# A change to a kernel

A Trainium2 kernel in raw Bass. Each change is traced through the code before it is run; then its result is given, and at the end why.

## The inputs

The reference program's inputs, by name, type and shape:

~~~text
x: float32 [8, 512, 32, 32]
L0_conv_norm_w: float32 [512]
L0_conv_norm_b: float32 [512]
L0_conv_qkv_w: float32 [1536, 512]
L0_conv_qkv_b: float32 [1536]
L0_conv_proj_w: float32 [512, 512]
L0_conv_proj_b: float32 [512]
L1_conv_gn_w: float32 [512]
L1_conv_gn_b: float32 [512]
L1_conv_proj_w: float32 [1536, 512]
L1_conv_proj_b: float32 [1536]
L1_conv_out_w: float32 [512, 512]
L1_conv_out_b: float32 [512]
~~~

## The kernel

This version passes the check below. Parts that the changes do not touch are left out, as marked.

~~~python
from contextlib import ExitStack
import concourse.bass as bass
import concourse.mybir as mybir
F32 = mybir.dt.float32
F32R = mybir.dt.float32r
ALU = mybir.AluOpType
ACT = mybir.ActivationFunctionType
AX = mybir.AxisListType
C, T = 512, 1024
HEADS, D = 8, 64
P = 128
KT = C // P
JT = T // P
NH = 512
HALVES = T // NH
PAIRS = HEADS // 2
# ... lines 17 to 19 left out
GAMMA, BETA = 0, 4
AHEAD = 11
OWN = 17
BV, BO = 9, 13
STACK = [0, 2, 0, 1, 0, 2, 0, 1]
QK1, QK2, QK3, QK0, WV0, WV1, WO0, WO1 = range(8)
CHUNKS = 8
SLOT = [0, 1, 2, 0, 1, 2, 0, 1]
CHUNK_ROW = {QK0: 0, QK1: 1, QK2: 2, QK3: 3, WV0: 4, WV1: 5, WO0: 6, WO1: 7}
QK_CHUNK = [QK0, QK1, QK2, QK3]
PRO_CHUNKS = [QK0, WV0, WV1]
PRO = len(PRO_CHUNKS)
DRAINED_BY = {"q": "dve", "k": "dve", "max": "dve", "mrow": "act", "den": "act",
              "gm": "dve", "gv": "dve", "v": "act", "out": "dve"}
FOR_ACT, FOR_DVE = ("q", "k", "mrow", "den", "v"), ("max", "gm", "gv", "out")
def qk_items(pair):
    return [(kind, pair, n) for kind in "qk" for n in range(HALVES)]
def max_items(head):
    return [("max", head, i) for i in range(JT * HALVES)]
def spread(items, counts):
    out, at = [], 0
    for c in counts:
        out.append(items[at:at + c])
# ... lines 43 to 53 stand in the diff
        if h > 0:
            steps[h][1].append(("den", h - 1, 0))
        if last and h == HEADS - 1:
            continue
        if h % 2:
            qk = qk_items((h + 1) // 2)
            steps[h][0] += qk[:2]
            steps[h][1] += qk[2:]
# ... lines 62 to 79 left out
    items = []
    for kt in range(KT):
# ... lines 82 to 84 left out
def drained(items, who):
    return sum(DRAINED_BY[k] == who for k, _, _ in items)
def per_unit(items, kinds):
    return sum(k in kinds for k, _, _ in items)
class Count:
    def __init__(self, first, each):
        self.first, self.each = first, each
    def after(self, u, n):
        return u * self.each + (self.first + n)
def build(nc, x, weights, params, state, units, images):
    loop_items, pro_items = unit_items(False), prologue_items()
    assert len(loop_items) % 2 == 0 and len(pro_items) % 2 == 0
    DRAINED = {who: Count(drained(pro_items, who), drained(loop_items, who)) for who in ("dve", "act")}
    FILLED = {who: Count(per_unit(pro_items, kinds), per_unit(loop_items, kinds))
              for who, kinds in (("act", FOR_ACT), ("dve", FOR_DVE))}
    QKS = Count(4, 16)
    STEPS = Count(0, HEADS * JT)
    ADDS = Count(0, 3 * HEADS)
    HEADC = Count(0, HEADS)
    MAXC = Count(1, HEADS)
# ... lines 105 to 111 stand in the diff
    def sb(name, shape, dt=F32):
        return ctx.enter_context(nc.sbuf_tensor(name, shape, dt))
    def pb(name, shape):
        return ctx.enter_context(nc.psum_tensor(name, shape, F32))
    def sem(name):
        return ctx.enter_context(nc.semaphore(name))
    with ctx:
        x_tile = [sb(f"x_tile{i}", [P, T]) for i in range(2)]
        h_hi = sb("h_hi", [P, KT, T], F32R)
        h_lo = sb("h_lo", [P, KT, T], F32R)
        v_sb = sb("v_sb", [P, JT, C])
        w_stage = [sb(f"w_stage{i}", [P, 1024]) for i in range(2)]
        w_hi = sb("w_hi", [P, 3, 1024], F32R)
        w_lo = sb("w_lo", [P, 3, 1024], F32R)
        q_hh = [sb(f"q_hh{i}", [P, T], F32R) for i in range(3)]
        q_lm = [sb(f"q_lm{i}", [D + 1, T], F32R) for i in range(3)]
        k_hl = [sb(f"k_hl{i}", [P, T], F32R) for i in range(3)]
        k_h1 = [sb(f"k_h1{i}", [D + 1, T], F32R) for i in range(3)]
        probs = [sb(f"probs{i}", [P, T]) for i in range(4)]
        sum_dve = sb("sum_dve", [P, T])
        sum_pool = sb("sum_pool", [P, T])
        dens = sb("dens", [P, NH])
# ... lines 134 to 140 stand in the diff
        ident_r = sb("ident_r", [P, P], F32R)
        group_avg = sb("group_avg", [P, P])
        ones = sb("ones", [P, D])
        mx = sb("mx", [P, JT, HALVES])
        mcol = sb("mcol", [P, JT], F32R)
        stats = sb("stats", [P, HALVES, 6])
        meanvar = sb("meanvar", [P, 2])
        gmean = [sb(f"gmean{i}", [P, 1]) for i in range(2)]
# ... lines 149 to 158 stand in the diff
        x_loaded = [sem(f"x_loaded{i}") for i in range(2)]
        w_loaded = [sem(f"w_loaded{i}") for i in range(2)]
        resid_loaded = [sem(f"resid_loaded{i}") for i in range(3)]
        ahead_loaded = sem("ahead_loaded")
        own_loaded = sem("own_loaded")
        stored = [sem(f"stored{i}") for i in range(3)]
        filled = {"act": sem("filled_for_act"), "dve": sem("filled_for_dve")}
        scores_made = sem("scores_made")
# ... lines 167 to 195 stand in the diff
            n = 2 if chunk in (WV0, WV1) else 4
            return (w_hi[:, SLOT[chunk], :].rearrange("p (k c) -> p k c", k=n),
                    w_lo[:, SLOT[chunk], :].rearrange("p (k c) -> p k c", k=n))
        def qk_params(kind, pair):
# ... lines 200 to 205 stand in the diff
                    body(u, False)
            body(units - 1, True)
        @block.sync
        def _(sp):
            def load_chunk(n, nth, row, first):
                if not first:
                    sp.wait_ge(w_split, nth)
                sp.dma_start(w_stage[n][:, :], row).then_inc(w_loaded[n], 16)
            sp.dma_start(ahead[:, :], params[0, :, 0:AHEAD]).then_inc(ahead_loaded, 16)
            for kt in range(2):
                sp.dma_start(x_tile[kt][:, :], x[0, kt * P:(kt + 1) * P, :]).then_inc(x_loaded[kt], 16)
            for n in range(2):
                load_chunk((n + 1) % 2, n, weights[0, CHUNK_ROW[PRO_CHUNKS[n]]], True)
            for kt in range(2, KT):
                sp.wait_ge(h_made, kt - 1)
                sp.dma_start(x_tile[kt % 2][:, :], x[0, kt * P:(kt + 1) * P, :]).then_inc(x_loaded[kt % 2], 16)
            load_chunk(1, 1, weights[0, CHUNK_ROW[PRO_CHUNKS[2]]], False)
            for b in range(images):
                sp.dma_start(state[b], x[b]).then_inc(stored[b % 3], 16)
            def unit(u, last):
                def held(value):
                    return value if isinstance(value, int) else sp.snap(value)
                layer, here, made = held(u // images), held(u + 0), held(u + images)
                if not last:
# ... lines 230 to 247 stand in the diff
                chunk(QK3)
                if not last:
                    chunk(QK0)
                    for b in range(3):
                        sp.wait_ge(stored[b], earlier[b])
                    sp.dma_start(ahead[:, :], params[after, :, 0:AHEAD]).then_inc(ahead_loaded, 16)
                    sp.wait_ge(h_made, gn_done[0])
                    x_load(0)
# ... lines 256 to 291 stand in the diff
            nc.gpsimd.memset(ident[:, :], 0.0).then_inc(masks, 1)
            nc.gpsimd.memset(group_avg[:, :], 1.0 / GROUP).then_inc(masks, 1)
            nc.gpsimd.memset(ones[:, :], 1.0).then_inc(consts_pool, 1)
            nc.gpsimd.memset(minus_half[:, :], -0.5).then_inc(consts_pool, 1)
            pool.wait_ge(masks, 2)
            nc.gpsimd.affine_select(out=ident[:, :], in_=ident[:, :], compare_op=ALU.not_equal, fill=1.0,
                                    base=0, pattern=[[-1, P]], channel_multiplier=1).then_inc(consts_pool, 1)
            by_group = group_avg[:, :].rearrange("p (g c) -> p g c", c=GROUP)
            nc.gpsimd.affine_select(out=by_group, in_=by_group, compare_op=ALU.is_ge, fill=0.0, base=0,
                                    pattern=[[-GROUP, P // GROUP], [0, GROUP]], channel_multiplier=1).then_inc(masks, 1)
            pool.wait_ge(masks, 3)
# ... lines 303 to 338 stand in the diff
                        upto = items[:items.index(("den", h - 1, 0)) + 1]
                        pool.wait_ge(filled["act"], FILLED["act"].after(u, per_unit(upto, FOR_ACT)))
                    if k > 0:
                        pool.wait_ge(adds_pool, ADDS.after(u, 3 * h + k))
# ... lines 343 to 366 stand in the diff
            def filled_of(kinds_items, item):
                upto = kinds_items[:kinds_items.index(item) + 1]
                return per_unit(upto, FOR_ACT)
            def qk_hi(item, bank, heads, col, par):
                kind, _, n = item
                for half, s in enumerate(heads):
                    rows = slice(half * D, (half + 1) * D)
                    src, bias = work[bank][rows, :], par[rows, col:col + 1]
                    cols = slice(n * NH, (n + 1) * NH)
                    if kind == "q":
                        outs = (q_hh[s][0:D, cols], q_hh[s][D:P, cols])
                    else:
                        outs = (k_hl[s][0:D, cols], k_h1[s][0:D, cols])
# ... lines 380 to 383 left out
            def mrow(item, bank, s):
                n = item[2]
                nc.scalar.activation(q_lm[s][D:D + 1, n * NH:(n + 1) * NH], work[bank][0:1, :], ACT.Copy,
                                     scale=-1.0).then_inc(act_drained, 1)
            def take(items, item, at):
                kind, a, n = item
                bank = items.index(item) % 2
                act.wait_ge(filled["act"], at(filled_of(items, item)))
                if kind in "qk":
                    pair = a % PAIRS
                    par, col = qk_params(kind, pair)
                    qk_hi(item, bank, (STACK[2 * pair], STACK[2 * pair + 1]), col, par)
                elif kind == "mrow":
                    mrow(item, bank, STACK[a % HEADS])
                elif kind == "den":
# ... lines 399 to 417 stand in the diff
                        act.wait_ge(values_used, STEPS.after(u, h * JT + j - 3))
                        mine = adds_pool if j % 2 else adds_dve
                        need = {4: 3 * h + 1, 5: 3 * h + 1, 0: 3 * h - 1, 1: 3 * h - 1, 2: 3 * h, 3: 3 * h}.get(j)
                        if need is not None:
                            act.wait_ge(mine, ADDS.after(u, need))
                    nc.scalar.activation(probs[j % 4][:, :], s_ps[j % 2][:, :], ACT.Exp, scale=SCALE).then_inc(exps_done, 1)
                for h in range(HEADS):
                    if h == 1:
                        act.wait_ge(own_loaded, Count(0, 16).after(u, 16))
                    if h == HEADS - 1 and not last:
                        act.wait_ge(ahead_loaded, Count(16, 16).after(u, 16))
                    for j in range(JT):
                        if j < JT - 1:
                            exp(h, j)
                        for item in steps[h][j]:
                            if item[0] in ("q", "k", "mrow", "den"):
# ... lines 434 to 441 stand in the diff
                    if item == ("v", 1, 0):
# ... lines 443 to 448 stand in the diff
            v = nc.vector
            def filled_of(items, item):
                upto = items[:items.index(item) + 1]
                return per_unit(upto, FOR_DVE)
            def qks_of(items, item):
                upto = items[:items.index(item) + 1]
                return per_unit(upto, ("q", "k"))
            def qk_lo(item, bank, heads, col, par):
                kind, _, n = item
                cols = slice(n * NH, (n + 1) * NH)
                for half, s in enumerate(heads):
                    rows = slice(half * D, (half + 1) * D)
# ... lines 461 to 468 left out
            def gn_stats(kt, nth_load, nth):
                dve.wait_ge(x_loaded[kt % 2], nth_load)
                for n in range(HALVES):
                    v.bn_stats(stats[:, n, :], x_tile[kt % 2][:, n * NH:(n + 1) * NH]).then_inc(stats_parts, 1)
                dve.wait_ge(stats_parts, 2 * nth + 2)
                v.memset(pace[:, :], 0.0)
                v.bn_aggr(meanvar[:, :], stats[:, :, :]).then_inc(stats_made, 1)
            def gn_mean(kt, bank, nth):
                v.tensor_tensor(spread_sq[:, :], meanvar[:, 0:1], work[bank][:, 0:1], ALU.subtract).then_inc(spread_steps, 1)
                v.tensor_copy(gmean[kt % 2][:, :], work[bank][:, 0:1]).then_inc(dve_drained, 1)
                dve.wait_ge(spread_steps, 2 * nth + 1)
                v.tensor_tensor(spread_sq[:, :], spread_sq[:, :], spread_sq[:, :], ALU.mult).then_inc(spread_steps, 1)
                dve.wait_ge(spread_steps, 2 * nth + 2)
                v.tensor_tensor(spread_sq[:, :], spread_sq[:, :], meanvar[:, 1:2], ALU.add).then_inc(spread_made, 1)
# ... lines 483 to 500 stand in the diff
                ins.then_inc(dve_drained, 1)
            def maxima(drained_to, nth):
                dve.wait_ge(dve_drained, drained_to)
                v.tensor_tensor(mcol[:, :], mx[:, :, 0], mx[:, :, 1], ALU.max).then_inc(maxima_made, 1)
            def take(items, item, at, u):
                kind, a, n = item
                bank = items.index(item) % 2
                upto = drained(items[:items.index(item) + 1], "dve")
                if kind in "qk":
                    pair = a % PAIRS
                    par, col = qk_params(kind, pair)
                    dve.wait_ge(hi_made, at("qk", qks_of(items, item)))
                    qk_lo(item, bank, (STACK[2 * pair], STACK[2 * pair + 1]), col, par)
                    return
                dve.wait_ge(filled["dve"], at("filled", filled_of(items, item)))
                if kind == "max":
                    maximum(item, bank, None)
                    if n == JT * HALVES - 1:
                        maxima(at("drained", upto), None)
                elif kind == "gm":
                    gn_mean(a, bank, at("gn", a))
# ... lines 522 to 531 stand in the diff
                return n
            for s in range(3):
                v.memset(k_h1[s][D:D + 1, :].bitcast(F32), 1.0).then_inc(consts_dve, 1)
            dve.wait_ge(consts_pool, 4)
            v.tensor_copy(ident_r[:, :], ident[:, :]).then_inc(consts_dve, 1)
            dve.wait_ge(ahead_loaded, 16)
            for kt in range(KT):
# ... lines 539 to 545 stand in the diff
            def unit(u, last):
                items, steps = unit_items(last), unit_steps(last)
                def at(what, n):
                    return {"qk": QKS, "filled": FILLED["dve"], "drained": DRAINED["dve"], "gn": GN}[what].after(u, n)
                def add(h, k):
# ... lines 551 to 553 left out
                    dve.wait_ge(exps_done, STEPS.after(u, h * JT + j + 1))
                    first = probs[0] if k == 0 else sum_dve
                    v.tensor_tensor(sum_dve[:, :], first[:, :], probs[j % 4][:, :], ALU.add).then_inc(adds_dve, 1)
                def reciprocal(h, piece):
                    if piece == 0:
                        upto = items[:items.index(("den", h, 0)) + 1]
                        dve.wait_ge(act_drained, DRAINED["act"].after(u, drained(upto, "act")))
                    cols = slice(piece * P, (piece + 1) * P)
# ... lines 562 to 579 stand in the diff
                    if h == 5 and not last:
                        dve.wait_ge(ahead_loaded, Count(16, 16).after(u, 16))
                    for j in range(JT):
# ... lines 583 to 607 stand in the diff
            over_units(dve, unit)
        @block.tensor
        def _(pe):
# ... lines 611 to 617 left out
            def fill(items, item, prior, u):
                kind, a, n = item
                pos = items.index(item)
                bank = work[pos % 2]
                if pos < 2:
                    if prior is not None:
                        pe.wait_ge(dve_drained, prior("dve", 0))
                        pe.wait_ge(act_drained, prior("act", 0))
                else:
                    who = DRAINED_BY[items[pos - 2][0]]
                    upto = drained(items[:pos - 1], who)
                    pe.wait_ge(dve_drained if who == "dve" else act_drained, upto if prior is None else prior(who, upto))
                if kind in "qk":
# ... lines 631 to 636 stand in the diff
                elif kind == "max":
                    s = STACK[a % HEADS]
                    t, half = divmod(n, HALVES)
                    mm(bank[:, :], q_hh[s][0:D, t * P:(t + 1) * P], k_hl[s][0:D, half * NH:(half + 1) * NH],
                       start=True, stop=True).then_inc(filled["dve"], 1)
                elif kind == "mrow":
                    for t in range(JT // HALVES):
                        last = mm(bank[0:1, t * P:(t + 1) * P], mcol[:, n * 4 + t:n * 4 + t + 1], ident_r[:, :],
                                  start=True, stop=True)
                    last.then_inc(filled["act"], 1)
                elif kind == "den":
                    for half in range(HALVES):
                        out, cols = bank[half * D:(half + 1) * D, :], slice(half * NH, (half + 1) * NH)
# ... lines 650 to 656 left out
                elif kind == "v":
# ... lines 658 to 662 left out
                    last.then_inc(filled["act"], 1)
                elif kind == "out":
                    wh, wl = w_tiles(WO0 if a < 2 else WO1)
                    cols = slice(a % 2 * P, (a % 2 + 1) * P)
# ... lines 667 to 669 left out
                    last.then_inc(filled["dve"], 1)
            pe.wait_ge(consts_pool, 4)
            pe.wait_ge(consts_dve, 4)
            for item in pro_items:
                kind, a, n = item
                if kind == "gm":
                    pe.wait_ge(stats_made, a + 1)
# ... lines 677 to 683 stand in the diff
                elif kind == "mrow" and n == 0:
                    pe.wait_ge(maxima_made, 1)
                fill(pro_items, item, None, 0)
            def unit(u, last):
                items, steps = unit_items(last), unit_steps(last)
                def prior(who, n):
                    return DRAINED[who].after(u, n)
                def scores(h, j):
# ... lines 692 to 694 left out
                    if j == 0:
                        at = prologue_or(items, h)
                        pe.wait_ge(act_drained, DRAINED["act"].after(u, at))
# ... lines 698 to 705 left out
                def values(h, j):
                    pe.wait_ge(exps_done, STEPS.after(u, h * JT + j + 1))
                    if j == 0 and h >= 2:
                        pe.wait_ge(o_normed, HEADC.after(u, h - 1))
                    for half in range(HALVES):
                        done = mm(o_ps[h % 2][half * D:(half + 1) * D, :], v_sb[:, j, h * D:(h + 1) * D],
                                  probs[j % 4][:, half * NH:(half + 1) * NH], start=(j == 0), stop=(j == JT - 1))
                    done.then_inc(values_used, 1)
                def ready(item):
                    kind, a, n = item
                    if kind == "gm":
                        pe.wait_ge(stats_made, GN.after(u, a + 1))
                    elif kind == "gv":
                        pe.wait_ge(spread_made, GN.after(u, a + 1))
# ... lines 720 to 727 stand in the diff
                    elif kind == "mrow" and n == 0:
                        pe.wait_ge(maxima_made, MAXC.after(u, a))
                    elif kind == "den":
                        pe.wait_ge(adds_dve, ADDS.after(u, 3 * a + 3))
                        pe.wait_ge(adds_pool, ADDS.after(u, 3 * a + 3))
                    elif kind == "v" and a == 0:
                        pe.wait_ge(w_split, CHUNKC.after(u, WV1 + 1))
# ... lines 735 to 762 stand in the diff
                return drained(items[:items.index(("mrow", h, HALVES - 1)) + 1], "act")
            over_units(pe, unit)
_WEIGHTS = ("L0_conv_qkv_w", "L0_conv_proj_w", "L1_conv_proj_w", "L1_conv_out_w")
def lay_out(inputs):
# ... lines 767 to 775 left out
    weights = np.zeros((2, 8, P, 1024), np.float32)
    params = np.zeros((2, P, AHEAD + OWN), np.float32)
    for n, (gamma, beta, wqkv, bqkv, wo, bo) in enumerate(layers):
# ... lines 779 to 803 left out
    weights, params = lay_out(inputs)
# ... lines 805 to 807 left out
    state = nc.dram_tensor("state", (3 * images, C, T), F32, kind="ExternalOutput").ap()
# ... lines 809 to 811 left out
~~~

## The check

Each version is built for the chip and then run in the instruction-level simulator with its race detector on. The run must end, and the outputs must be finite and agree with the reference within bounds. A version can fail by a data race, a semaphore race, a deadlock, NaN or inf, wrong values, a read of memory that it has not written, or a refusal by the build. The simulator fills memory that was never written with NaN and refuses most reads of bytes that still belong to an earlier tile. The race detector takes semaphore waits and drains, with what follows from them, as order. Queue order serves between TensorE's matmuls and transposes, except in the row-tile case below; on another engine it does not order a compute instruction's write after an earlier compute instruction's read, whatever the distance. It also counts as data races, when nothing orders them, two engines on one PSUM bank and 32-partition quadrant, reads included; two matmuls from different row tiles of one tiling mode into one bank and quadrant; and two Pool instructions in which different Q7 cores both read or both write the same 16 partitions, the cores being counted from each operand's start partition. A wait on an engine's compute instruction covers its earlier compute instructions. Most reads of SBUF or PSUM bytes last written under another tensor's name are refused, padding included.

## Change 1, to the kernel above

~~~diff
--- before.py
+++ after.py
@@ -43,11 +43,16 @@
         at += c
     assert at == len(items)
     return out
-STATS_AT = {(4, 4): 0, (4, 6): 1, (5, 6): 2, (6, 0): 3}
+STATS_AT = {(4, 4): 0, (4, 6): 1, (5, 7): 2, (6, 1): 3}
 GROUP_AT = {(4, 5): [("gm", 0)], (4, 7): [("gv", 0), ("gm", 1)], (5, 1): [("gv", 1)],
-            (5, 7): [("gm", 2)], (6, 1): [("gv", 2), ("gm", 3)], (6, 3): [("gv", 3)]}
-APPLY_AT = {(5, 2): 0, (5, 3): 1, (6, 2): 2, (6, 4): 3}
-RSTD_AT = {(4, 2): [0], (5, 0): [1], (6, 0): [2, 3]}
+            (6, 0): [("gm", 2)], (6, 2): [("gv", 2), ("gm", 3)], (6, 4): [("gv", 3)]}
+GAIN_AT = {(5, 1): 0, (5, 3): 1, (6, 4): 2, (6, 6): 3}
+APPLY_AT = {(5, 2): 0, (5, 4): 1, (6, 5): 2, (6, 7): 3}
+RSTD_AT = {(4, 2): [0], (5, 0): [1], (6, 0): [2], (6, 1): [3]}
+H_LOW_AT = {(5, 0): 0, (5, 1): 1, (6, 2): 2, (7, 0): 3}
+SPLIT_AT = {0: QK1, 1: QK2, 2: QK3, 3: QK0, 4: WV0, 6: WV1, 7: WO0}
+SPLIT_AT_LAST = {0: QK1, 1: QK2, 2: QK3, 4: WO0, 6: WO1}
+SPLIT_STEP = 2
 def unit_steps(last):
     steps = [[[] for _ in range(JT)] for _ in range(HEADS)]
     for h in range(HEADS):
@@ -101,11 +106,12 @@
     STEPS = Count(0, HEADS * JT)
     ADDS = Count(0, 3 * HEADS)
     HEADC = Count(0, HEADS)
+    PAIRC = Count(0, PAIRS)
     MAXC = Count(1, HEADS)
     MROWS = Count(2, 2 * HEADS)
     CHUNKC = Count(PRO, CHUNKS)
     GN = Count(KT, KT)
-    RESIDS = [Count(0, 16 * len(range(b, KT * HALVES, 3))) for b in range(3)]
+    RESIDS = [Count(0, 16 * len(range(b, KT, 3))) for b in range(3)]
     STORES = [Count(16 * len(range(b, images, 3)), RESIDS[b].each) for b in range(3)]
     assert images >= 3
     ctx = ExitStack()
@@ -134,7 +140,7 @@
         o_nat = sb("o_nat", [P, T])
         o_hi = sb("o_hi", [P, PAIRS, T], F32R)
         o_lo = sb("o_lo", [P, PAIRS, T], F32R)
-        resid = [sb(f"resid{i}", [P, NH]) for i in range(3)]
+        resid = [*x_tile, sb("resid", [P, T])]
         ahead = sb("ahead", [P, AHEAD])
         own = sb("own", [P, OWN])
         ident = sb("ident", [P, P])
@@ -149,10 +155,10 @@
         spread_sq = sb("spread_sq", [P, 1])
         veps = [sb(f"veps{i}", [P, 1]) for i in range(2)]
         rstd = [sb(f"rstd{i}", [P, 1]) for i in range(2)]
-        gain = sb("gain", [P, 1])
+        gain = [sb(f"gain{i}", [P, 1]) for i in range(2)]
+        shift = [sb(f"shift{i}", [P, 1]) for i in range(2)]
         minus_half = sb("minus_half", [P, 1])
         pace = sb("pace", [P, 1])
-        pool_pace = sb("pool_pace", [P, 1])
         s_ps = [pb(f"s_ps{i}", [P, T]) for i in range(2)]
         work = [pb(f"work{i}", [P, NH]) for i in range(2)]
         o_ps = [pb(f"o_ps{i}", [P, NH]) for i in range(2)]
@@ -167,29 +173,29 @@
         values_used = sem("values_used")
         act_drained = sem("act_drained")
         hi_made = sem("hi_made")
+        w_hi_made = sem("w_hi_made")
+        applied = sem("applied")
         exps_done = sem("exps_done")
         o_hi_made = sem("o_hi_made")
         dve_drained = sem("dve_drained")
-        gn_scaled = sem("gn_scaled")
-        h_hi_made = sem("h_hi_made")
+        shifts_made = sem("shifts_made")
         consts_dve = sem("consts_dve")
         adds_dve = sem("adds_dve")
         maxima_made = sem("maxima_made")
         recips_made = sem("recips_made")
         o_normed = sem("o_normed")
-        o_lo_made = sem("o_lo_made")
         mx_parts = sem("mx_parts")
         stats_parts = sem("stats_parts")
         spread_steps = sem("spread_steps")
         gains_made = sem("gains_made")
         stats_made = sem("stats_made")
         spread_made = sem("spread_made")
-        h_made = sem("h_made")
         consts_pool = sem("consts_pool")
         masks = sem("masks")
         adds_pool = sem("adds_pool")
-        w_hi_made = sem("w_hi_made")
         w_split = sem("w_split")
+        h_made = sem("h_made")
+        o_lo_made = sem("o_lo_made")
         rstd_made = sem("rstd_made")
         block = ctx.enter_context(nc.Block())
         def w_tiles(chunk):
@@ -200,6 +206,8 @@
             if pair == 0:
                 return ahead, 8 + (kind == "k")
             return own, 3 * (pair - 1) + (kind == "k")
+        def chunk_place(i, last):
+            return QK3 + 1 + i - WO0 if last and i >= WO0 else i
         def over_units(eng, body):
             if units > 1:
                 with eng.Fori(0, units - 1) as u:
@@ -230,62 +238,60 @@
                     after, nxt = held((u + 1) // images), held(u + 1)
                 items = unit_items(last)
                 splits = [held(CHUNKC.after(u, i - 1)) for i in range(CHUNKS if not last else QK3 + 3)]
-                gn_done = [held(GN.after(u, k)) for k in range(3)] if not last else []
-                outs = [held(DRAINED["dve"].after(u, drained(items[:items.index(("out", m, n)) + 1], "dve")))
-                        for m in range(KT) for n in range(HALVES)]
-                stores = [held(STORES[i % 3].after(u, 16 * (i // 3 + 1))) for i in range(KT * HALVES)]
+                gn_done = {k: held(GN.after(u, k)) for k in (0, 1, 2, KT)} if not last else {}
+                outs = [held(DRAINED["dve"].after(u, drained(items[:items.index(("out", m, HALVES - 1)) + 1], "dve")))
+                        for m in range(KT)]
+                stores = [held(STORES[m % 3].after(u, 16 * (m // 3 + 1))) for m in range(KT if last else KT - 3)]
                 earlier = [held(STORES[b].after(u, 0)) for b in range(3)]
                 def chunk(i):
                     of = after if i in (QK0, WV0, WV1) else layer
                     load_chunk(i % 2, splits[i], weights[of, CHUNK_ROW[i]], False)
                 def x_load(kt):
                     sp.dma_start(x_tile[kt % 2][:, :], state[nxt, kt * P:(kt + 1) * P, :]).then_inc(x_loaded[kt % 2], 16)
-                def rows(m, n):
-                    return (slice(m * P, (m + 1) * P), slice(n * NH, (n + 1) * NH))
+                def rows(m):
+                    return slice(m * P, (m + 1) * P)
                 chunk(QK1)
                 sp.dma_start(own[:, :], params[layer, :, AHEAD:]).then_inc(own_loaded, 16)
                 chunk(QK2)
                 chunk(QK3)
                 if not last:
                     chunk(QK0)
-                    for b in range(3):
-                        sp.wait_ge(stored[b], earlier[b])
+                    sp.wait_ge(stored[0], earlier[0])
+                    sp.wait_ge(stored[1], earlier[1])
                     sp.dma_start(ahead[:, :], params[after, :, 0:AHEAD]).then_inc(ahead_loaded, 16)
+                    sp.wait_ge(stored[2], earlier[2])
                     sp.wait_ge(h_made, gn_done[0])
                     x_load(0)
                     x_load(1)
                     chunk(WV0)
                     chunk(WV1)
+                    chunk(WO0)
                     sp.wait_ge(h_made, gn_done[1])
                     x_load(2)
                     sp.wait_ge(h_made, gn_done[2])
                     x_load(3)
-                    chunk(WO0)
                     chunk(WO1)
+                    sp.wait_ge(h_made, gn_done[KT])
                 else:
-                    for n, i in enumerate((WO0, WO1)):
-                        sp.wait_ge(w_split, splits[QK3 + 1 + n])
-                        sp.dma_start(w_stage[(QK3 + 1 + n) % 2][:, :], weights[layer, CHUNK_ROW[i]]).then_inc(
-                            w_loaded[(QK3 + 1 + n) % 2], 16)
-                def load(i):
-                    if i >= 3:
-                        sp.wait_ge(stored[i % 3], stores[i - 3])
-                    r, c = rows(*divmod(i, HALVES))
-                    sp.dma_start(resid[i % 3][:, :], state[here, r, c]).then_inc(resid_loaded[i % 3], 16)
-                if last:
+                    for i in (WO0, WO1):
+                        place = chunk_place(i, last)
+                        load_chunk(place % 2, splits[place], weights[layer, CHUNK_ROW[i]], False)
                     for b in range(3):
                         sp.wait_ge(stored[b], earlier[b])
-                load(0)
-                load(1)
-                for i in range(KT * HALVES):
-                    if i + 2 < KT * HALVES:
-                        load(i + 2)
-                    r, c = rows(*divmod(i, HALVES))
-                    sp.wait_ge(dve_drained, outs[i])
-                    sp.dma_start(state[made, r, c], resid[i % 3][:, :]).then_inc(stored[i % 3], 16)
+                def load(m):
+                    if m >= 3:
+                        sp.wait_ge(stored[m % 3], stores[m - 3])
+                    sp.dma_start(resid[m % 3][:, :], state[here, rows(m), :]).then_inc(resid_loaded[m % 3], 16)
+                for m in range(3):
+                    load(m)
+                for m in range(KT):
+                    if m == 1:
+                        load(3)
+                    sp.wait_ge(dve_drained, outs[m])
+                    sp.dma_start(state[made, rows(m), :], resid[m % 3][:, :]).then_inc(stored[m % 3], 16)
                 if last:
-                    for i in range(KT * HALVES - 3, KT * HALVES):
-                        sp.wait_ge(stored[i % 3], stores[i])
+                    for m in range(1, KT):
+                        sp.wait_ge(stored[m % 3], stores[m])
             over_units(sp, unit)
         @block.gpsimd
         def _(pool):
@@ -303,36 +309,33 @@
             nc.gpsimd.affine_select(out=by_group, in_=by_group, compare_op=ALU.is_ge, fill=0.0, base=GROUP - 1,
                                     pattern=[[GROUP, P // GROUP], [0, GROUP]], channel_multiplier=-1).then_inc(consts_pool, 1)
             pool.wait_ge(consts_pool, 4)
-            def split(chunk, stage, nth, loads):
-                pool.wait_ge(w_loaded[stage], loads)
-                nc.gpsimd.tensor_tensor(pool_pace[:, :], minus_half[:, :], minus_half[:, :], ALU.add)
-                nc.gpsimd.tensor_copy(w_hi[:, SLOT[chunk], :], w_stage[stage][:, :]).then_inc(w_hi_made, 1)
+            def w_low(chunk, stage, nth):
                 pool.wait_ge(w_hi_made, nth + 1)
                 nc.gpsimd.tensor_tensor(w_lo[:, SLOT[chunk], :], w_stage[stage][:, :],
                                         w_hi[:, SLOT[chunk], :].bitcast(F32), ALU.subtract).then_inc(w_split, 1)
+            def h_low(kt, nth):
+                pool.wait_ge(applied, nth + 1)
+                nc.gpsimd.tensor_tensor(h_lo[:, kt, :], x_tile[kt % 2][:, :], h_hi[:, kt, :].bitcast(F32),
+                                        ALU.subtract).then_inc(h_made, 1)
             def rstd_of(kt, drained_to):
                 pool.wait_ge(dve_drained, drained_to)
                 nc.gpsimd.tensor_tensor(rstd[kt % 2][:, :], veps[kt % 2][:, :], minus_half[:, :], ALU.pow).then_inc(rstd_made, 1)
-            split(QK0, 1, 0, 16)
-            split(WV0, 0, 1, 16)
             for kt in range(KT):
                 rstd_of(kt, drained(pro_items[:pro_items.index(("gv", kt, 0)) + 1], "dve"))
-            split(WV1, 1, 2, 32)
+                if kt < 2:
+                    w_low(PRO_CHUNKS[kt], (kt + 1) % 2, kt)
+                h_low(kt, kt)
+            w_low(WV1, 1, 2)
             def unit(u, last):
                 items = unit_items(last)
-                def split_here(i, place=None):
-                    place = i if place is None else place
-                    stage = place % 2
-                    loads = Count(16 * (1 + stage), 64).after(u, 16 * (place // 2 + 1))
-                    if i in (QK1, QK2, QK3):
-                        pool.wait_ge(filled["act"], FILLED["act"].after(u, 0))
-                        pool.wait_ge(filled["dve"], FILLED["dve"].after(u, 0))
-                    else:
-                        user = {QK0: ("k", 1, 1), WV0: ("k", 2, 1), WV1: ("k", 3, 1),
-                                WO0: ("k", 1 if last else 4, 1), WO1: ("k", 2, 1) if last else ("v", JT - 1, 0)}[i]
-                        upto = items[:items.index(user) + 1]
-                        pool.wait_ge(filled["act"], FILLED["act"].after(u, per_unit(upto, FOR_ACT)))
-                    split(i, stage, CHUNKC.after(u, place), loads)
+                splits = SPLIT_AT_LAST if last else SPLIT_AT
+                def w_low_here(i):
+                    place = chunk_place(i, last)
+                    w_low(i, place % 2, CHUNKC.after(u, place))
+                def o_low(pair):
+                    pool.wait_ge(o_hi_made, PAIRC.after(u, pair + 1))
+                    nc.gpsimd.tensor_tensor(o_lo[:, pair, :], o_nat[:, :], o_hi[:, pair, :].bitcast(F32),
+                                            ALU.subtract).then_inc(o_lo_made, 1)
                 def add(h, k):
                     j = 2 * k + 3
                     if k == 0 and h > 0:
@@ -343,24 +346,23 @@
                     pool.wait_ge(exps_done, STEPS.after(u, h * JT + j + 1))
                     first = probs[1] if k == 0 else sum_pool
                     nc.gpsimd.tensor_tensor(sum_pool[:, :], first[:, :], probs[j % 4][:, :], ALU.add).then_inc(adds_pool, 1)
-                before = {0: QK1, 1: QK2, 2: QK3}
-                if not last:
-                    before.update({3: QK0, 4: WV0, 6: WV1})
                 for h in range(HEADS):
-                    if h in before:
-                        split_here(before[h])
                     for k in range(3):
                         if not last:
                             for kt in RSTD_AT.get((h, k), []):
                                 upto = items[:items.index(("gv", kt, 0)) + 1]
                                 rstd_of(kt, DRAINED["dve"].after(u, drained(upto, "dve")))
+                            if (h, k) in H_LOW_AT:
+                                kt = H_LOW_AT[h, k]
+                                h_low(kt, GN.after(u, kt))
+                        if k == 1 and h in splits:
+                            w_low_here(splits[h])
+                        if k == 0 and h in (3, 5, 7):
+                            o_low(h // 2 - 1)
                         add(h, k)
+                o_low(PAIRS - 1)
                 if not last:
-                    split_here(WO0)
-                    split_here(WO1)
-                else:
-                    split_here(WO0, QK3 + 1)
-                    split_here(WO1, QK3 + 2)
+                    w_low_here(WO1)
             over_units(pool, unit)
         @block.scalar
         def _(act):
@@ -399,19 +401,46 @@
                     nc.scalar.copy(dens[:, :], work[bank][:, :]).then_inc(act_drained, 1)
                 else:
                     nc.scalar.copy(v_sb[:, a, :], work[bank][:, :]).then_inc(act_drained, 1)
+            def w_high(chunk, stage, loads):
+                act.wait_ge(w_loaded[stage], loads)
+                nc.scalar.copy(w_hi[:, SLOT[chunk], :], w_stage[stage][:, :]).then_inc(w_hi_made, 1)
+            def gn_apply(kt, nth):
+                act.wait_ge(shifts_made, nth + 1)
+                g, b = gain[kt % 2][:, :], shift[kt % 2][:, :]
+                nc.scalar.activation(h_hi[:, kt, :], x_tile[kt % 2][:, :], ACT.Identity, bias=b, scale=g)
+                nc.scalar.activation(x_tile[kt % 2][:, :], x_tile[kt % 2][:, :], ACT.Identity, bias=b,
+                                     scale=g).then_inc(applied, 1)
             act.wait_ge(ahead_loaded, 16)
+            w_high(QK0, 1, 16)
+            w_high(WV0, 0, 16)
+            for kt in range(KT):
+                gn_apply(kt, kt)
+            act.wait_ge(w_split, 1)
+            w_high(WV1, 1, 32)
             for item in pro_items:
                 if item[0] in FOR_ACT:
                     take(pro_items, item, lambda n: n)
             def unit(u, last):
                 items, steps = unit_items(last), unit_steps(last)
+                splits = SPLIT_AT_LAST if last else SPLIT_AT
                 def at(n):
                     return FILLED["act"].after(u, n)
-                def o_high(h):
-                    rows = slice(h % 2 * D, (h % 2 + 1) * D)
-                    act.wait_ge(o_normed, HEADC.after(u, h + 1))
-                    nc.scalar.activation(o_hi[rows, h // 2, :], o_nat[rows, :], ACT.Identity,
-                                         bias=own[rows, BV + h // 2:BV + h // 2 + 1]).then_inc(o_hi_made, 1)
+                def o_high(pair):
+                    act.wait_ge(o_normed, HEADC.after(u, 2 * pair + 2))
+                    bias = own[:, BV + pair:BV + pair + 1]
+                    nc.scalar.activation(o_hi[:, pair, :], o_nat[:, :], ACT.Identity, bias=bias)
+                    nc.scalar.activation(o_nat[:, :], o_nat[:, :], ACT.Identity, bias=bias).then_inc(o_hi_made, 1)
+                def w_high_here(i):
+                    place = chunk_place(i, last)
+                    if i in (QK1, QK2, QK3):
+                        act.wait_ge(filled["act"], FILLED["act"].after(u, 0))
+                        act.wait_ge(filled["dve"], FILLED["dve"].after(u, 0))
+                    else:
+                        user = {QK0: ("k", 1, 1), WV0: ("k", 2, 1), WV1: ("k", 3, 1),
+                                WO0: ("k", 1 if last else 4, 1), WO1: ("k", 2, 1) if last else ("v", JT - 1, 0)}[i]
+                        upto = items[:items.index(user) + 1]
+                        act.wait_ge(filled["act"], FILLED["act"].after(u, per_unit(upto, FOR_ACT)))
+                    w_high(i, place % 2, Count(16 * (1 + place % 2), 64).after(u, 16 * (place // 2 + 1)))
                 def exp(h, j):
                     act.wait_ge(scores_made, STEPS.after(u, h * JT + j + 1))
                     if h > 0 or j >= 4:
@@ -434,15 +463,22 @@
                                 take(items, item, at)
                         if j == JT - 1:
                             exp(h, j)
-                        if j == 7 and h > 0:
-                            o_high(h - 1)
+                        if j == JT - 1 and h in (2, 4, 6):
+                            o_high(h // 2 - 1)
+                        if j == SPLIT_STEP and h in splits:
+                            w_high_here(splits[h])
+                        if not last and (h, j) in APPLY_AT:
+                            kt = APPLY_AT[h, j]
+                            gn_apply(kt, GN.after(u, kt))
                 for item in unit_tail(last):
                     if item[0] in ("den", "v"):
                         take(items, item, at)
                     if item == ("v", 1, 0):
-                        o_high(HEADS - 1)
+                        o_high(PAIRS - 1)
                 if last:
-                    o_high(HEADS - 1)
+                    o_high(PAIRS - 1)
+                else:
+                    w_high_here(WO1)
             over_units(act, unit)
         @block.vector
         def _(dve):
@@ -483,18 +519,14 @@
             def gn_var(kt, bank):
                 done = v.tensor_scalar(veps[kt % 2][:, :], work[bank][:, 0:1], EPS, None, ALU.add)
                 done.then_inc(dve_drained, 1)
-            def gn_apply(kt, nth):
+            def gn_gain(kt, nth):
                 dve.wait_ge(rstd_made, nth + 1)
-                v.tensor_tensor(gain[:, :], rstd[kt % 2][:, :], ahead[:, GAMMA + kt:GAMMA + kt + 1], ALU.mult).then_inc(gains_made, 1)
+                v.tensor_tensor(gain[kt % 2][:, :], rstd[kt % 2][:, :], ahead[:, GAMMA + kt:GAMMA + kt + 1],
+                                ALU.mult).then_inc(gains_made, 1)
                 dve.wait_ge(gains_made, nth + 1)
-                v.tensor_scalar(x_tile[kt % 2][:, :], x_tile[kt % 2][:, :], gmean[kt % 2][:, :], gain[:, :],
-                                ALU.subtract, ALU.mult).then_inc(gn_scaled, 1)
-                beta = ahead[:, BETA + kt:BETA + kt + 1]
-                dve.wait_ge(gn_scaled, nth + 1)
-                v.tensor_scalar(h_hi[:, kt, :], x_tile[kt % 2][:, :], beta, None, ALU.add).then_inc(h_hi_made, 1)
-                dve.wait_ge(h_hi_made, nth + 1)
-                v.scalar_tensor_tensor(out=h_lo[:, kt, :], in0=x_tile[kt % 2][:, :], scalar=beta,
-                                       in1=h_hi[:, kt, :].bitcast(F32), op0=ALU.add, op1=ALU.subtract).then_inc(h_made, 1)
+                v.scalar_tensor_tensor(out=shift[kt % 2][:, :], in0=gmean[kt % 2][:, :], scalar=gain[kt % 2][:, :],
+                                       in1=ahead[:, BETA + kt:BETA + kt + 1], op0=ALU.mult, op1=ALU.subtract,
+                                       reverse1=True).then_inc(shifts_made, 1)
             def maximum(item, bank, nth_head):
                 t, n = divmod(item[2], HALVES)
                 ins = v.reduce_max(mx[:, t, n:n + 1], work[bank][:, :], axis=AX.X)
@@ -522,10 +554,11 @@
                 elif kind == "gv":
                     gn_var(a, bank)
                 elif kind == "out":
-                    i = a * HALVES + n
-                    dve.wait_ge(resid_loaded[i % 3], RESIDS[i % 3].after(u, 16 * (i // 3 + 1)))
-                    done = v.scalar_tensor_tensor(out=resid[i % 3][:, :], in0=work[bank][:, :],
-                                                  scalar=own[:, BO + a:BO + a + 1], in1=resid[i % 3][:, :],
+                    tile, cols = resid[a % 3], slice(n * NH, (n + 1) * NH)
+                    if n == 0:
+                        dve.wait_ge(resid_loaded[a % 3], RESIDS[a % 3].after(u, 16 * (a // 3 + 1)))
+                    done = v.scalar_tensor_tensor(out=tile[:, cols], in0=work[bank][:, :],
+                                                  scalar=own[:, BO + a:BO + a + 1], in1=tile[:, cols],
                                                   op0=ALU.add, op1=ALU.add)
                     done.then_inc(dve_drained, 1)
             def before_loop(what, n):
@@ -539,7 +572,7 @@
                 gn_stats(kt, 16 * (kt // 2 + 1), kt)
                 take(pro_items, ("gm", kt, 0), before_loop, 0)
                 take(pro_items, ("gv", kt, 0), before_loop, 0)
-                gn_apply(kt, kt)
+                gn_gain(kt, kt)
             for item in pro_items:
                 if item[0] in ("q", "k", "max"):
                     take(pro_items, item, before_loop, 0)
@@ -562,18 +595,13 @@
                     v.reciprocal(dens[:, cols], dens[:, cols]).then_inc(recips_made, 1)
                 def normalize(h):
                     dve.wait_ge(recips_made, Count(0, 4 * HEADS).after(u, 4 * h + 4))
+                    if h >= 2 and h % 2 == 0:
+                        dve.wait_ge(o_lo_made, PAIRC.after(u, h // 2))
                     for half in range(HALVES):
                         rows = slice(half * D, (half + 1) * D)
                         done = v.tensor_tensor(o_nat[h % 2 * D:(h % 2 + 1) * D, half * NH:(half + 1) * NH],
                                                o_ps[h % 2][rows, :], dens[rows, :], ALU.mult)
                     done.then_inc(o_normed, 1)
-                def o_low(h):
-                    rows = slice(h % 2 * D, (h % 2 + 1) * D)
-                    dve.wait_ge(o_hi_made, HEADC.after(u, h + 1))
-                    v.scalar_tensor_tensor(out=o_lo[rows, h // 2, :], in0=o_nat[rows, :],
-                                           scalar=own[rows, BV + h // 2:BV + h // 2 + 1],
-                                           in1=o_hi[rows, h // 2, :].bitcast(F32),
-                                           op0=ALU.add, op1=ALU.subtract).then_inc(o_lo_made, 1)
                 for h in range(HEADS):
                     if h == 1:
                         dve.wait_ge(own_loaded, Count(0, 16).after(u, 16))
@@ -583,25 +611,23 @@
                         if not last and (h, j) in STATS_AT:
                             kt = STATS_AT[h, j]
                             gn_stats(kt, Count(32, 32).after(u, 16 * (kt // 2 + 1)), GN.after(u, kt))
-                        for item in steps[h][j]:
-                            if DRAINED_BY[item[0]] == "dve":
-                                take(items, item, at, u)
-                        if not last and (h, j) in APPLY_AT:
-                            kt = APPLY_AT[h, j]
-                            gn_apply(kt, GN.after(u, kt))
+                        mine = [i for i in steps[h][j] if DRAINED_BY[i[0]] == "dve"]
+                        for item in mine[:1]:
+                            take(items, item, at, u)
                         if j in (3, 5, 7):
                             add(h, (j - 3) // 2)
+                        for item in mine[1:]:
+                            take(items, item, at, u)
+                        if not last and (h, j) in GAIN_AT:
+                            kt = GAIN_AT[h, j]
+                            gn_gain(kt, GN.after(u, kt))
                         if h > 0 and 2 <= j <= 5:
                             reciprocal(h - 1, j - 2)
                         if h > 0 and j == 6:
                             normalize(h - 1)
-                        if h > 1 and j == 0:
-                            o_low(h - 2)
-                o_low(HEADS - 2)
                 for piece in range(4):
                     reciprocal(HEADS - 1, piece)
                 normalize(HEADS - 1)
-                o_low(HEADS - 1)
                 for item in unit_tail(last):
                     if item[0] == "out":
                         take(items, item, at, u)
@@ -631,6 +657,8 @@
                     wh, wl = w_tiles(QK_CHUNK[a % PAIRS])
                     cols = slice(0, P) if kind == "q" else slice(P, 2 * P)
                     for k in range(KT):
+                        if kind == "q" and n == 0 and a in (0, PAIRS):
+                            pe.wait_ge(h_made, k + 1 if prior is None else GN.after(u, k + 1))
                         last = three(bank[:, :], (wh[:, k, cols], wl[:, k, cols]),
                                      (h_hi[:, k, n * NH:(n + 1) * NH], h_lo[:, k, n * NH:(n + 1) * NH]), k, KT)
                     last.then_inc(filled["act"], 1)
@@ -677,7 +705,6 @@
                 elif kind == "gv":
                     pe.wait_ge(spread_made, a + 1)
                 elif kind == "q" and n == 0:
-                    pe.wait_ge(h_made, KT)
                     pe.wait_ge(w_split, PRO)
                 elif kind == "max" and n == 0:
                     pe.wait_ge(dve_drained, drained(pro_items[:pro_items.index(item)], "dve"))
@@ -720,8 +747,6 @@
                     elif kind == "q" and n == 0:
                         chunk = QK_CHUNK[a % PAIRS]
                         pe.wait_ge(w_split, CHUNKC.after(u, chunk + 1))
-                        if a == PAIRS:
-                            pe.wait_ge(h_made, GN.after(u, KT))
                     elif kind == "max" and n == 0 and a % 2 == 0:
                         upto = items[:items.index(("k", a // 2, HALVES - 1)) + 1]
                         pe.wait_ge(dve_drained, DRAINED["dve"].after(u, drained(upto, "dve")))
@@ -734,29 +759,29 @@
                         pe.wait_ge(w_split, CHUNKC.after(u, WV1 + 1))
                     elif kind == "out" and n == 0 and a % 2 == 0:
                         if a == 0:
-                            pe.wait_ge(o_lo_made, HEADC.after(u, HEADS))
-                        place = (WO0 if a == 0 else WO1) if not last else QK3 + 1 + a // 2
-                        pe.wait_ge(w_split, CHUNKC.after(u, place + 1))
+                            pe.wait_ge(o_lo_made, PAIRC.after(u, PAIRS))
+                        pe.wait_ge(w_split, CHUNKC.after(u, chunk_place(WO0 if a == 0 else WO1, last) + 1))
+                def make(item):
+                    ready(item)
+                    fill(items, item, prior, u)
                 for h in range(HEADS):
                     for j in range(JT):
                         rows = steps[h][j]
-                        if j == JT - 1:
-                            for item in rows:
-                                ready(item)
-                                fill(items, item, prior, u)
+                        first = len(rows) if j == JT - 1 else max(0, len(rows) - 3)
+                        for item in rows[:first]:
+                            make(item)
                         scores(h, j)
+                        for item in rows[first:first + 1]:
+                            make(item)
                         if j > 0:
                             values(h, j - 1)
                         elif h > 0:
                             values(h - 1, JT - 1)
-                        if j < JT - 1:
-                            for item in rows:
-                                ready(item)
-                                fill(items, item, prior, u)
+                        for item in rows[first + 1:]:
+                            make(item)
                 values(HEADS - 1, JT - 1)
                 for item in unit_tail(last):
-                    ready(item)
-                    fill(items, item, prior, u)
+                    make(item)
             def prologue_or(items, h):
                 if h == 0:
                     return 0
~~~

### Trace

1. Hunks in order.
 - Tables: STATS_AT, GROUP_AT, APPLY_AT and RSTD_AT move; GAIN_AT, H_LOW_AT, SPLIT_AT, SPLIT_AT_LAST and SPLIT_STEP are new.
 - `build` counts: PAIRC is added; RESIDS counts whole rows over KT.
 - Buffers: `resid = [*x_tile, sb("resid", [P, T])]`; `gain` becomes a pair, `shift` pair is new, `pool_pace` goes.
 - Semaphores: `applied` and `shifts_made` are new; `gn_scaled` and `h_hi_made` go.
 - `chunk_place` is new.
 - SP: row loads and stores of [P, T], `gn_done` as a dict, WO0 moved earlier.
 - Pool: `split` becomes `w_low`; `h_low` and `o_low` arrive.
 - ACT: `w_high`, two-instruction `gn_apply`, two-instruction `o_high`.
 - DVE: `gn_gain` replaces `gn_apply`; "out" uses row tiles; `normalize` waits on o_lo_made; `o_low` goes; item order changes.
 - PE: h_made waits move into `fill`; o_lo_made is counted by pair; fills move around scores and values.

2. Operands and space. Resid storage was three [P, 512] fp32 tiles, 6 KiB per partition; the new one is 4 KiB beyond x_tile. Growth is negative apart from a few [P, 1] tiles. `w_high` copies SBUF fp32 to F32R on ACT, and `o_hi` was already an F32R output of an ACT activation. The [P, 1] scale and bias pointers are legal by the Trainium skill's ScalarE page. Pool reads only SBUF in `h_low` and `o_low`. For `shift`, mult gives mean*gain, and the reversed subtract gives beta - mean*gain. No refusal shows.

3. Could the prologue deadlock? SP loads ahead, x0, x1, QK0 into stage 1 and WV0 into stage 0. ACT runs `w_high(QK0, 1, 16)` and `w_high(WV0, 0, 16)`, giving w_hi_made 2. DVE, PE and Pool produce stats, gm, gv and rstd for kt 0; `gn_gain(0)` raises shifts_made to 1; ACT raises applied to 1. Pool does `w_low(QK0)`, which waits w_hi_made 1, then `h_low(0)`, which waits applied 1 and makes h_made 1. SP waits h_made 1 for x2 and 2 for x3. The WV1 load waits w_split 1, and ACT waits w_split 1 and w_loaded[1] 32. Each wait has an earlier producer, so the prologue advances.

4. The prologue's x_tile reuse. Does the DMA of x2 into x_tile[0] overtake a reader? It waits h_made 1, raised by Pool's `h_low(0)`, which waited applied 1. That increment sits on ACT's second activation, and a wait covers ACT's earlier one. DVE's bn_stats reads precede shifts_made. The DMA side is ordered.

5. Inside ACT's `gn_apply`, for kt = 0:
 `nc.scalar.activation(h_hi[:, kt, :], x_tile[kt % 2][:, :], ACT.Identity, bias=b, scale=g)`
 `nc.scalar.activation(x_tile[kt % 2][:, :], x_tile[kt % 2][:, :], ACT.Identity, bias=b, scale=g).then_inc(applied, 1)`
 The first reads all 1024 columns of x_tile[0] on 128 partitions; the second writes those same bytes. Is the write ordered after the read? The only wait is `act.wait_ge(shifts_made, nth + 1)`, before both. The first carries no increment, nothing waits on its completion, and no drain stands between. The check states that on an engine other than TensorE queue order does not order a write after an earlier read. The Trainium skill's Bass-level caution agrees in kind: its VectorE page warns that back-to-back instructions need a semaphore even for data dependencies on one engine. The pair is therefore unordered.

6. Could a later wait save the pair? `applied` is raised by the writing instruction itself, so Pool's wait orders both against Pool, not against each other. The old code had no such pair: DVE scaled x_tile in place first, raised gn_scaled, waited, and then only read x_tile for h_hi and h_lo. The removal of gn_scaled goes with a reversed order in which the in-place write comes last. The race stands for kt 0 through 3 in the prologue, and for the loop's four calls.

7. `o_high` has the same form: the first activation reads `o_nat[:, :]` into `o_hi[:, pair, :]`, and the second writes `o_nat[:, :]` in place, with only `o_normed` awaited before both. For pair 0 at (2, 7) the wait is o_normed 2. It is a second unordered write after read, met later.

8. Remaining waits, briefly. Pool's `o_low(0)` at (3, 0) waits o_hi_made 1, raised by ACT at (2, 7). `normalize(2)` runs at (3, 6) and waits o_lo_made 1 before overwriting o_nat. In a middle trip, gv 3 is filled at (6, 4), while Pool's rstd 3 precedes its add k = 1 of head 6. DVE's gain 3 is at (6, 6), apply 3 at (6, 7), h_low 3 at (7, 0), and PE's q of pair 4 at (7, 0). That chain moves forward without a cycle.

9. Weight chunks. In a non-last unit WO0 is index 6, stage 0; its load waits w_split 3 + 5 = 8, reached when WV0 is split at head 4. WO1 is index 7 and waits for 9, reached at head 6. In the last unit `chunk_place` gives WO0 place 3 and WO1 place 4, against `splits` of length QK3 + 3 = 5. The indices fit.

10. Resid aliasing. `load(0)` and `load(1)` write x_tile; the non-last unit waits h_made at GN.after(u, 4), after all four h_low reads. The last unit has no GN and waits the earlier stores. `load(3)` reuses resid[0] after the m = 0 store. `STORES` for b = 0 has 2 rows per unit and `stores[0]` is 16 past the base, so the counts agree.

11. Weighing. The ACT write after read in `gn_apply(0)` is met first, on every schedule, in the prologue, before any loop wait could matter. No build refusal or earlier hang appears in the printed lines. The forecast is a data race on x_tile[0] between the two ACT activations, with `o_nat` in `o_high` repeating the fault later.

Verdict before the run: it fails with a data race (chance of passing: 6 in 100).

### Result

The version passed the check.

## Why change 1 passed

A near version failed with a data race:

~~~text
RaceCondition: Serialization hazard (Pool instruction with Q7 core 4 reading SBUF partitions 64-79 then Pool instruction with Q7 core 0 reading SBUF partitions 64-79): the earlier instruction is Pool instruction #36 and engine Pool is only synchronized with Pool instructions through #35 when the current instruction issues; two Q7 cores both reading, or both writing, the same 16 SBUF partitions at the same time can corrupt data and hang the Pool engine (seen on trn2 hardware). Make the Pool engine wait for the earlier instruction's completion before it issues the current one.
Earlier instruction:
[cut]
~~~

From that version to this one (the hunks that bear on the fault; 2 others are left out):

~~~diff
--- before.py
+++ after.py
@@ -107,4 +107,5 @@
     ADDS = Count(0, 3 * HEADS)
     HEADC = Count(0, HEADS)
+    PAIRC = Count(0, PAIRS)
     MAXC = Count(1, HEADS)
     MROWS = Count(2, 2 * HEADS)
@@ -331,8 +333,7 @@
                     place = chunk_place(i, last)
                     w_low(i, place % 2, CHUNKC.after(u, place))
-                def o_low(h):
-                    rows = slice(h % 2 * D, (h % 2 + 1) * D)
-                    pool.wait_ge(o_hi_made, HEADC.after(u, h + 1))
-                    nc.gpsimd.tensor_tensor(o_lo[rows, h // 2, :], o_nat[rows, :], o_hi[rows, h // 2, :].bitcast(F32),
+                def o_low(pair):
+                    pool.wait_ge(o_hi_made, PAIRC.after(u, pair + 1))
+                    nc.gpsimd.tensor_tensor(o_lo[:, pair, :], o_nat[:, :], o_hi[:, pair, :].bitcast(F32),
                                             ALU.subtract).then_inc(o_lo_made, 1)
                 def add(h, k):
@@ -357,9 +358,8 @@
                         if k == 1 and h in splits:
                             w_low_here(splits[h])
-                        if k == 0 and h > 1:
-                            o_low(h - 2)
+                        if k == 0 and h in (3, 5, 7):
+                            o_low(h // 2 - 1)
                         add(h, k)
-                o_low(HEADS - 2)
-                o_low(HEADS - 1)
+                o_low(PAIRS - 1)
                 if not last:
                     w_low_here(WO1)
@@ -426,10 +426,9 @@
                 def at(n):
                     return FILLED["act"].after(u, n)
-                def o_high(h):
-                    rows = slice(h % 2 * D, (h % 2 + 1) * D)
-                    act.wait_ge(o_normed, HEADC.after(u, h + 1))
-                    bias = own[rows, BV + h // 2:BV + h // 2 + 1]
-                    nc.scalar.activation(o_hi[rows, h // 2, :], o_nat[rows, :], ACT.Identity, bias=bias)
-                    nc.scalar.activation(o_nat[rows, :], o_nat[rows, :], ACT.Identity, bias=bias).then_inc(o_hi_made, 1)
+                def o_high(pair):
+                    act.wait_ge(o_normed, HEADC.after(u, 2 * pair + 2))
+                    bias = own[:, BV + pair:BV + pair + 1]
+                    nc.scalar.activation(o_hi[:, pair, :], o_nat[:, :], ACT.Identity, bias=bias)
+                    nc.scalar.activation(o_nat[:, :], o_nat[:, :], ACT.Identity, bias=bias).then_inc(o_hi_made, 1)
                 def w_high_here(i):
                     place = chunk_place(i, last)
@@ -465,6 +464,6 @@
                         if j == JT - 1:
                             exp(h, j)
-                        if j == JT - 1 and h > 0:
-                            o_high(h - 1)
+                        if j == JT - 1 and h in (2, 4, 6):
+                            o_high(h // 2 - 1)
                         if j == SPLIT_STEP and h in splits:
                             w_high_here(splits[h])
@@ -476,7 +475,7 @@
                         take(items, item, at)
                     if item == ("v", 1, 0):
-                        o_high(HEADS - 1)
+                        o_high(PAIRS - 1)
                 if last:
-                    o_high(HEADS - 1)
+                    o_high(PAIRS - 1)
                 else:
                     w_high_here(WO1)
@@ -597,6 +596,6 @@
                 def normalize(h):
                     dve.wait_ge(recips_made, Count(0, 4 * HEADS).after(u, 4 * h + 4))
-                    if h >= 2:
-                        dve.wait_ge(o_lo_made, HEADC.after(u, h - 1))
+                    if h >= 2 and h % 2 == 0:
+                        dve.wait_ge(o_lo_made, PAIRC.after(u, h // 2))
                     for half in range(HALVES):
                         rows = slice(half * D, (half + 1) * D)
@@ -761,5 +760,5 @@
                     elif kind == "out" and n == 0 and a % 2 == 0:
                         if a == 0:
-                            pe.wait_ge(o_lo_made, HEADC.after(u, HEADS))
+                            pe.wait_ge(o_lo_made, PAIRC.after(u, PAIRS))
                         pe.wait_ge(w_split, CHUNKC.after(u, chunk_place(WO0 if a == 0 else WO1, last) + 1))
                 def make(item):
~~~

The change moves `o_low` from VectorE, where per-head row halves raised no Q7 question, to Pool. There the place most likely to break is the operands' start partition. The version keeps it right with `o_lo[:, pair, :], o_nat[:, :], o_hi[:, pair, :]`: all three operands start at partition 0. The other printed Pool tensor instructions also start at 0, so each block of 16 partitions stays with one core throughout.

The near version used `rows = slice(h % 2 * D, (h % 2 + 1) * D)`, which starts at 64 for odd heads. The message counts cores from that start: core 0 reads partitions 64-79, which core 4 read in an earlier full-height instruction. Pool was synchronized only through #35, not #36. The later instruction is an odd-head `o_low`, whose operands are the only printed Pool operands that start at 64; which full-height instruction was #36 is not shown, since the listing is cut. The deciding rule comes from the check and the message.

Going by pairs forces the rest: `PAIRC`, `o_high(pair)` waiting for `2 * pair + 2` normalized heads, o_lo_made in `normalize` before an even head overwrites `o_nat`, and the count of PAIRS before "out".

The trace in hindsight. Steps 5 and 6 called the pair in `gn_apply` a certain race, and step 7 said the same of `o_high`; step 11 rested its forecast on them. Both pairs stand in the passing version, and the detector accepted them, so neither is a fault for the check. The steps treated the second activation as a bare write. It is `nc.scalar.activation(x_tile[kt % 2][:, :], x_tile[kt % 2][:, :], ...)`: it reads the same bytes, in the same pattern, that it writes. The Trainium skill's SBUF page gives ScalarE one read port, so the earlier reads likely come first on the chip. Which rule the detector applied is not shown.

Step 5's support was also misplaced: the VectorE page's warning concerns reads after writes, not a write after a read.

No step visited Pool start partitions. Step 2 stopped at "Pool reads only SBUF in `h_low` and `o_low`", although the check names the Q7 rule. The counts in steps 3, 4 and 8 to 10 hold.

To carry over. When elementwise work moves to Pool, compare each operand's start partition with those of neighbouring Pool instructions, because a start of 64 gives the same partitions to another Q7 core. Before calling an in-place instruction an unordered write, note that it also reads those bytes.
